# A change to a kernel

A Trainium2 kernel in Tile for eight cores. Each change is traced through the code before it is run; then its result is given, and at the end why.

## The inputs

From the reference program:

~~~python
kernel_name = 'mk_decoder_preln_d1_seqx_r8_fc4bb7'
~~~

The reference program's inputs, by name, type and shape, before any split over the cores:

~~~text
x: bfloat16 [32, 128, 128]
ctx_1024: bfloat16 [32, 77, 128]
L0_attn_Wq: bfloat16 [128, 128]
L0_attn_bq: bfloat16 [128]
L0_attn_Wk: bfloat16 [128, 128]
L0_attn_bk: bfloat16 [128]
L0_attn_Wv: bfloat16 [128, 128]
L0_attn_bv: bfloat16 [128]
L0_attn_Wo: bfloat16 [128, 128]
L0_attn_bo: bfloat16 [128]
L0_attn_m: bfloat16 [16]
L0_xattn_fm_w: bfloat16 [8, 8]
L0_xattn_fm_b: bfloat16 [8]
L0_xattn_fc_w: bfloat16 [128, 256]
L0_xattn_fc_b: bfloat16 [128]
L0_ffn_router_w: bfloat16 [16, 128]
L0_ffn_gate_up_proj: bfloat16 [16, 128, 256]
L0_ffn_down_proj: bfloat16 [16, 128, 128]
L0_ffn_shared_gate_w: bfloat16 [512, 128]
L0_ffn_shared_up_w: bfloat16 [512, 128]
L0_ffn_shared_down_w: bfloat16 [128, 512]
~~~

## The kernel

This version passes the check below. Parts that the changes do not touch are left out, as marked.

~~~python
from contextlib import ExitStack
from concourse import mybir
import concourse.bass as bass
AF = mybir.ActivationFunctionType
ALU = mybir.AluOpType
DT = mybir.dt
AX = mybir.AxisListType
F32, F16, BF16 = DT.float32, DT.float16, DT.bfloat16
B, T, D, H, K = 4, 128, 128, 16, 77
SHIFT_LN2 = 6
SH = SHIFT_LN2 * 0.6931471805599453
SSCALE = 2.0 ** (2 * SHIFT_LN2) / 128.0 ** 0.5
OFFSET = 70.0
def input_shard_spec():
    ax = ("core_a", "core_b", "hbm")
    return {"x": (ax, None, None), "ctx_1024": (ax, None, None)}
def fv(ap, dims, off=0):
    return bass.AP(ap.tensor, ap.offset + off, [ap.ap[0]] + [list(d) for d in dims])
def kernel(tc, ins, outs):
    nc = tc.nc
    ins = {k: v[:] for k, v in ins.items()}
    x, ctxi = ins["x"], ins["ctx_1024"]
    V, S, P, G = nc.vector, nc.scalar, nc.tensor, nc.gpsimd
    out = outs[0][:]
    with tc.sbuf_pool(name="cst", bufs=1) as cp, tc.sbuf_pool(name="wk", bufs=1) as wp, \
# ... lines 26 to 29 left out
        def ct(shape, dt, name):
            return cp.tile(shape, dt, name=name)
        sfx = [""]
        kept = {}
        def kt_(shape, dt, name):
            if name not in kept:
                kept[name] = ct(shape, dt, name)
            return kept[name]
        def wt(shape, dt, name, bufs=2):
            return wp.tile(shape, dt, name=name + sfx[0], bufs=1 if sfx[0] else bufs)
        def pa(shape=(128, 512), dt=F32):
            return ps.tile(list(shape), dt, name="pa", bufs=2, tag="pa")
        def pp():
            return px.tile([128, 2, 512], F32, name="pp", bufs=2, tag="pp")
        def gt(shape=(128, 512), dt=F32):
            return pf[0].tile(list(shape), dt, name="gt", bufs=2, tag="gt")
        def sb(shape=(128, 512), dt=F32):
            return pf[0].tile(list(shape), dt, name="sb", bufs=2, tag="sb")
        def switch_psum():
            early.close()
            pf.append(late.enter_context(tc.psum_pool(name="pf", bufs=1)))
        pm = pa
        xt = [ct([128, 2, D], BF16, f"xt{h}") for h in range(2)]
        wqkv = ct([128, 3 * D], BF16, "wqkv")
# ... lines 54 to 84 left out
        dma(out=wgu[:], in_=ins["L0_ffn_gate_up_proj"].rearrange("e h f -> h e f"))
        dma(out=wdn[:], in_=ins["L0_ffn_down_proj"].rearrange("e f h -> f e h"))
        ones32 = ct([128, 128], F32, "ones32")
        onesr = ct([1, 128], BF16, "onesr")
        nh = ct([128, 4], F32, "nh")
        offc = ct([128, 1], F32, "offc")
        LNN = 4.852030263919617
        nln = ct([1, 1], F32, "nln")
        warm = ct([128, 1], F32, "warm")
        identf = ct([128, 128], F32, "identf")
        idh = ct([128, 128], F16, "idh")
        idb = ct([128, 128], BF16, "idb")
        def consts():
            V.memset(nh[:], -0.5)
            V.memset(ones32[:], 1.0)
            V.memset(onesr[:], 1.0)
            V.memset(offc[:], OFFSET)
            V.memset(nln[:], -0.5 * LNN)
            G.affine_select(out=identf[:], in_=ones32[:], compare_op=ALU.is_equal, fill=0.0, base=0,
                            pattern=[[-1, 128]], channel_multiplier=1)
            for i, n in enumerate(("k", "v"), 1):
                G.dma_start(out=brow[:, i * D:(i + 1) * D], in_=ins[f"L0_attn_b{n}"].unsqueeze(0))
            dma2(out=xt[1][:], in_=xr[:, 2:4, :])
            dma2(out=fmw[:], in_=ins["L0_xattn_fm_w"])
            S.activation(warm[:], nh[:, 0:1], AF.Exp)
            dma2(out=fmb[:], in_=ins["L0_xattn_fm_b"].unsqueeze(0))
            dma2(out=mrow[:], in_=ins["L0_attn_m"].unsqueeze(0))
            V.tensor_copy(idh[:], identf[:])
            V.tensor_copy(idb[:], identf[:])
        hm8 = ct([128, H], F32, "hm8")
# ... lines 115 to 129 left out
        sgT, suT, sdT = [ct([128, 4, D], BF16, n) for n in ("sgT", "suT", "sdT")]
        def prep_pool():
            G.affine_select(out=hm8[:], in_=ones32[:, :H], compare_op=ALU.is_ge, fill=0.0, base=0,
                            pattern=[[-8, H]], channel_multiplier=1)
            G.affine_select(out=hm8[:], in_=hm8[:], compare_op=ALU.is_ge, fill=0.0, base=7,
                            pattern=[[8, H]], channel_multiplier=-1)
            for pr in range(2):
                G.affine_select(out=par8[:, pr, :], in_=ones32[:, :4], compare_op=ALU.is_ge, fill=0.0,
                                base=-16 * pr, pattern=[[-32, 4]], channel_multiplier=1)
                G.affine_select(out=par8[:, pr, :], in_=par8[:, pr, :], compare_op=ALU.is_ge, fill=0.0,
                                base=16 * pr + 15, pattern=[[32, 4]], channel_multiplier=-1)
            G.memset(mSH[:], -SH)
            G.iota(io[:], pattern=[[-1, 16]], base=16, channel_multiplier=0, allow_small_or_imprecise_dtypes=True)
        def prep_vf():
            for h in range(2):
                G.memset(vf[h][:].rearrange("p b h e -> p (b h e)"), 2.0 ** -SHIFT_LN2)
        def prep_par():
            V.tensor_reduce(par[:], par8[:], AX.X, ALU.add)
        scps = {}
        def sc_a():
            sm = ct([1, H], F32, "sm")
            S.activation(sm[:], mrow[:], AF.Tanh, scale=0.5)
            sm3 = ct([1, H], F32, "sm3")
            S.activation(sm3[:], sm[:], AF.Exp, scale=-0.5 * LNN, bias=nln[:])
            scps["sm3"] = sm3
        def sc_p():
            sm3 = scps["sm3"]
            scps[0] = pm()
            P.matmul(scps[0][:, :H], ones32[0:1, :], sm3[:], start=True, stop=True)
        def sc_b():
            hs8 = ct([128, H], F32, "hs8")
            V.tensor_tensor(hs8[:], scps[0][:, :H], hm8[:], ALU.mult)
            G.tensor_copy(maskS[:], fv(hs8[:], [(1, 16), (0, 8)]))
        fwT = ct([8, 16], BF16, "fwT")
        rep = ct([8, 128], BF16, "rep")
        brf = ct([1, 16], F32, "brf")
        def fm_t():
            fwp = scps["fw"] = pm((128, 1024), BF16)
            P.transpose(fwp[:8, :8], fmw[:], idb[:8, :8])
        def fm_a():
            fwp = scps["fw"]
            V.tensor_copy(fwT[:, 0:8], fwp[:8, :8])
            V.tensor_scalar(fwT[:, 8:16], fwp[:8, :8], -1.0, None, ALU.mult)
        def fm_g():
            G.tensor_copy(fv(rep[:], [(8, 16), (1, 8)]), fv(idb[:8, :8], [(0, 16), (1, 8)]))
            G.tensor_copy(brf[:, 0:8], fmb[:])
            G.tensor_scalar(brf[:, 8:16], fmb[:], -1.0, None, ALU.mult)
            G.tensor_copy(browf[:], fv(brf[:], [(0, 16), (1, 16)]))
        def fm_b():
            wfp = pm()
            P.matmul(wfp[:, :16], rep[:], fwT[:], start=True, stop=True, skip_group_check=True)
            P.matmul(wfp[:, 16:17], browf[:, 0:8, :].rearrange("p h e -> p (h e)"), onesr[:, 0:1], start=True, stop=True,
                     skip_group_check=True)
            V.tensor_scalar(bcol[:], wfp[:, 16:17], -SH, None, ALU.add)
            V.tensor_tensor(wf[:], fv(wfp[:], [(0, 16), (1, 16)]), fv(hm8[:], [(1, 16), (0, 16)]), ALU.mult)
        def prep_cxT():
            tp = pa((128, 1024), BF16)
            for b in range(B):
                P.transpose(tp[:, b * 78:b * 78 + 77], cx[:, b, :], idb[:K, :K])
            act_copy(cxT[:], fv(tp[:], [(78, 4), (1, 77)]))
        def prep_k(g):
            kp = pa()
            P.matmul(kp[:, :B * K], wf2[:, g * 128:(g + 1) * 128], cxT[:].rearrange("p b k -> p (b k)"),
                     start=True, stop=True)
            S.activation(kf[g][:].rearrange("p b k -> p (b k)"), kp[:, :B * K], AF.Exp, bias=bcol[:])
        def prep_kd(g):
            km = ct([128, B], F16, f"km{g}")
            V.tensor_reduce(km[:], kf[g][:], AX.X, ALU.max)
            kd = ct([128, B, K], F16, f"kd{g}")
            G.tensor_tensor(kd[:], kf[g][:], fv(km[:], [(1, B), (0, K)]), ALU.subtract)
            return kd
        def prep_kb(g, kd):
            for pr in range(2):
                V.tensor_scalar(kblk[g][:, :, pr, :], kd[:], par[:, pr:pr + 1], None, ALU.mult)
        def prep_v(b2):
            vp = pa()
            P.matmul(vp[:K, :], onesr[:, :K], fv(browf[:], [(0, 2), (1, 256)]), start=True, stop=False,
                     skip_group_check=True)
            for j in range(2):
                b = b2 * 2 + j
                P.matmul(vp[:K, j * 256:(j + 1) * 256], cxT[:, b, :], wf2, start=False, stop=(j == 1),
                         skip_group_check=True)
            S.activation(vf[b2][:, :, :, 0:16], vp[:K, :].rearrange("p (b h e) -> p b h e", b=2, h=16),
                         AF.Exp, bias=mSH[:K, :])
        def prep_fcT():
            tp = pa((128, 1024), BF16)
            for c in range(2):
                P.transpose(tp[:, c * 128:(c + 1) * 128], fcw[:, c * 128:(c + 1) * 128], idb[:])
            P.transpose(tp[:, 256:272], rwt[:], idb[:16, :16])
            S.activation(fcT[:].rearrange("p c f -> p (c f)"), tp[:, 0:256], AF.Copy)
            S.activation(rw[:], tp[:, 256:272], AF.Copy)
        def prep_sw(k, ev=None):
            src, dst, sc = ((sgw[:].rearrange("p c h -> p (c h)"), sgT, 1.0),
                            (suw[:].rearrange("p c h -> p (c h)"), suT, 1.0), (sdw[:], sdT, 1.0))[k]
            tp = sb((128, 1024), BF16) if k else pa((128, 1024), BF16)
            for c in range(4):
                P.transpose(tp[:, c * 128:(c + 1) * 128], src[:, c * 128:(c + 1) * 128], idb[:])
            (ev or act_copy)(dst[:].rearrange("p c f -> p (c f)"), tp[:, 0:512])
        R = [ps.tile([128, 2, D], F32, name=f"R{h}", bufs=1)[:] for h in range(2)]
        def ln_bn(src, name):
            st = wt([128, 2, 6], F32, name + "st")
            for j in range(2):
                V.bn_stats(st[:, j, :], src[:, j, :])
            return st
        def ln_ag(st, name):
            mv = wt([128, 2, 2], F32, name + "mv")
            for j in range(2):
                V.bn_aggr(mv[:, j, :], st[:, j, :])
            return mv
        def ln_stats(src, name):
            st = wt([128, 2, 6], F32, name + "st")
            mv = wt([128, 2, 2], F32, name + "mv")
            for j in range(2):
                V.bn_stats(st[:, j, :], src[:, j, :])
            for j in range(2):
                V.bn_aggr(mv[:, j, :], st[:, j, :])
            return mv
        def rs_pool(mv, name):
            ve = wt([128, 2], F32, name + "lv")
            V.tensor_scalar(ve[:], mv[:, :, 1], 1e-5, None, ALU.add)
            rs = wt([128, 2], F32, name + "rs")
            G.tensor_tensor(rs[:], ve[:], nh[:, :2], ALU.pow)
            return rs
        def ln_norm(src, mv, rs, name):
            xn = wt([128, 2, D], F16, name + "xn")
            for j in range(2):
                V.tensor_scalar(xn[:, j, :], src[:, j, :], mv[:, j, 0:1], rs[:, j:j + 1], ALU.subtract, ALU.mult)
            return xn
        def tposed(src, name, eng=None, o=None, tp=None):
            tp = tp or pa((128, 1024), F16)
            for j in range(2):
                P.transpose(tp[:, j * 128:(j + 1) * 128], src[:, j, :], idh[:])
            if o is None:
                o = wt([128, 256], F16, name)
            (eng or S.copy)(o[:], tp[:, :256])
            return o
        def act_copy(o, i, scale=1.0):
            S.activation(o, i, AF.Copy, scale=scale)
        qks, qTs, mms = {}, {}, {}
        def qk_bias(h):
            qks[h] = pp()
            for j in range(2):
                P.matmul(qks[h][:, j, 0:384], onesr[:], brow[:], start=True, stop=False, skip_group_check=True)
        def at_norm(h):
            mv = ln_stats(xt[h], "l1")
            return mv, rs_pool(mv, "l1")
        def at_xn(h, st):
            return ln_norm(xt[h], st[0], st[1], "l1")
        def at_T(xn):
            return tposed(xn, "xnT", act_copy)
        n2s, vvs, qkhs = {}, {}, {}
        def at_qkv(h, xnT):
            qk = qks[h]
            for j in range(2):
                P.matmul(qk[:, j, 0:384], xnT[:, j * 128:(j + 1) * 128], wqkv[:], start=False, stop=True,
                         skip_group_check=True)
            sq = wt([128, 2, 256], F32, "sq")
            S.activation(sq[:], qk[:, :, 0:256], AF.Square)
            n2s[h] = sq
        n2, rns = {}, {}
        def at_n2(h):
            n2[h] = wt([128, 64], F32, f"n2{h}")
            V.tensor_reduce(n2[h][:], n2s[h][:].rearrange("p b (h d) -> p (b h) d", d=8), AX.X, ALU.add)
        def at_rn():
            n2c, yi, rn = {}, {}, rns
            for h in range(2):
                n2c[h] = wt([128, 64], F32, f"n2c{h}")
                V.tensor_scalar(n2c[h][:], n2[h][:], 1e-24, None, ALU.max)
            for h in range(2):
                yi[h] = wt([128, 64], DT.int32, f"yi{h}")
                V.tensor_scalar(yi[h][:], n2c[h][:].bitcast(DT.int32), -0.5, 1597463007.0, ALU.mult, ALU.add)
                rn[h] = yi[h][:].bitcast(F32)
            t1, t2 = {}, {}
            for st in range(2):
                for h in range(2):
                    t1[h] = wt([128, 64], F32, f"nt1{st}{h}")
                    V.scalar_tensor_tensor(t1[h][:], n2c[h][:], -0.5, rn[h], ALU.mult, ALU.mult)
                for h in range(2):
                    t2[h] = wt([128, 64], F32, f"nt2{st}{h}")
                    V.tensor_tensor(t2[h][:], t1[h][:], rn[h], ALU.mult)
                for h in range(2):
                    r2 = wt([128, 64], F32, f"nr{st}{h}")
                    V.scalar_tensor_tensor(r2[:], t2[h][:], 1.5, rn[h], ALU.add, ALU.mult)
                    rn[h] = r2[:]
        def at_hat(h, k):
            hat = qkhs[h, k] = wt([128, 2, D], F16, f"hat{k}")
            V.tensor_tensor(hat[:].rearrange("p b (h d) -> p b h d", d=8),
                            fv(qks[h][:], [(512, 2), (8, 16), (1, 8)], off=128 * k),
                            fv(rns[h], [(32, 2), (1, 16), (0, 8)], off=16 * k), ALU.mult)
        def at_vv(h):
            vv = wt([128, 2, D], F16, "vv")
            S.activation(vv[:], qks[h][:, :, 256:384], AF.Copy)
            vvs[h] = vv
        stps = {}
        def at_S(h):
            stp = stps[h] = pa()
            for j in range(2):
                P.matmul(stp[:, j * 128:(j + 1) * 128], vvs[h][:, j, :], qkhs[h, 1][:, j, :], start=True, stop=True)
        def at_stm(h):
            stm = wt([128, 2, D], F16, "stm")
            V.tensor_tensor(stm[:], stps[h][:, :256].rearrange("p (b f) -> p b f", b=2),
                            fv(maskS[:], [(0, 2), (1, 128)]), ALU.mult)
            return stm
        def at_qT(h):
            tp = pp()[:].rearrange("p b f -> p (b f)").bitcast(F16)
            qTs[h] = tposed(qkhs[h, 0], None, act_copy, ct([128, 256], F16, f"qT{h}"), tp)
        def at_M(h, stm):
            mp = pa()
            for j in range(2):
                P.matmul(mp[:, j * 128:(j + 1) * 128], stm[:, j, :], wo[:], start=True, stop=True)
            mms[h] = ct([128, 2, D], F16, f"mm{h}")
            S.activation(mms[h][:].rearrange("p b f -> p (b f)"), mp[:, :256], AF.Copy)
        def pairs(h, dst):
            return h == 0 and dst is R[0]
        def add_pairs(b, lhs, off, rhs, start, stop, paired=False):
            for j in range(2):
                ls = fv(lhs, [(1, 64)], off=off + 64 * j) if paired else fv(lhs, [(2, 64)], off=off + j)
                P.matmul(R[0][64 * b:64 * b + 64, j, :], ls, rhs, start=start and j == 0,
                         stop=stop, skip_group_check=True)
        def x_bo(dst, h):
            if pairs(h, dst):
                for b in range(2):
                    add_pairs(b, idb[:], 0, xt[h][:, b, :], start=True, stop=False)
            else:
                P.matmul(dst, idb[:], xt[h][:], start=True, stop=False, skip_group_check=True)
            P.matmul(dst, onesr[:], fv(bo[:], [(0, 2), (1, D)]), start=False, stop=False, skip_group_check=True)
        def attn_add(dst, h):
            for j in range(2):
                if pairs(h, dst):
                    add_pairs(j, qTs[h][:], j * 128, mms[h][:, j, :], start=False, stop=True)
                    continue
                P.matmul(dst[:, j, :], qTs[h][:, j * 128:(j + 1) * 128], mms[h][:, j, :], start=False, stop=True,
                         skip_group_check=True)
        def x_fcb(h):
            P.matmul(R[h], onesr[:], fv(fcb[:], [(0, 2), (1, D)]), start=False, stop=False, skip_group_check=True)
        qf = {}
        def ln2_a(h):
            mv = ln_stats(R[h], "l2")
            return mv, rs_pool(mv, "l2")
        qps = {}
        def ln2_n(h, x1n, ev=None, then=None):
            x1T = tposed(x1n, "x1T", ev or act_copy)
            if then:
                then()
            qp = qps[h] = pa()
            for g in range(2):
                P.matmul(qp[:, g * 256:(g + 1) * 256], wf2[:, g * 128:(g + 1) * 128], x1T[:], start=True, stop=True,
                         skip_group_check=True)
        def ln2_q(h):
            qf[h] = wt([128, 2, 256], F16, "qf")
            S.activation(qf[h][:].rearrange("p g t -> p (g t)"), qps[h][:], AF.Exp, bias=bcol[:])
        pts, ovs, ohs, dcs = {}, {}, {}, {}
        def scores(b, pi, kk, shift=None):
            def q(i, g):
                qg = qf[b // 2][32 * i:32 * i + 32, g, :]
                return fv(qg, [(128, 2), (1, 64)], off=64 * b) if b < 2 else qg[:, (b - 2) * 128:(b - 1) * 128]
            sc = pp()
            for s in range(4):
                g, pr = divmod(s, 2)
                for ii in range(2):
                    i = 2 * pi + ii
                    P.matmul(sc[:K, ii, s * 128:(s + 1) * 128], kk[g][32 * i:32 * i + 32, b, pr, :],
                             q(i, g), start=(s == 0), stop=(shift is None),
                             skip_group_check=True)
            if shift is not None:
                for s in range(4):
                    for ii in range(2):
                        P.matmul(sc[:K, ii, s * 128:(s + 1) * 128], fv(shift[:], [(0, K)], off=4 * (2 * pi + ii) + s),
                                 idh[:], start=False, stop=True, skip_group_check=True)
            pts[b, pi] = wt([K, 8, 128], BF16, "pt", 4)
            if shift is None:
                S.activation(pts[b, pi][:].rearrange("p s t -> p (s t)"), sc[:K, :, :].rearrange("p i c -> p (i c)"),
                             AF.Exp, scale=SSCALE, bias=offc[:K, :])
            else:
                S.activation(pts[b, pi][:].rearrange("p s t -> p (s t)"), sc[:K, :, :].rearrange("p i c -> p (i c)"),
                             AF.Exp, scale=SSCALE)
        def xpv(b, pi):
            if pi == 0:
                ovs[b] = gt() if b == 3 else pa()
            ov = ovs[b]
            for i in (2 * pi, 2 * pi + 1):
                for s in range(4):
                    h = 8 * (s // 2) + 2 * i + s % 2
                    P.matmul(ov[:, h * 17:(h + 1) * 17], pts[b, pi][:, 4 * (i % 2) + s, :], vf[b // 2][:, b % 2, h, :],
                             start=True, stop=True, skip_group_check=True)
        def xnorm(b, part=False):
            ov = ovs[b]
            if b % 2 == 0:
                dcs[b // 2] = wt([128, 2, 16], F32, "dc")
            dc = dcs[b // 2][:, b % 2, :]
            V.tensor_scalar(dc, fv(ov[:], [(17, 16)], off=16), 1e-36, None, ALU.max)
            rc = wt([128, 16], F32, "rc")
            V.reciprocal(rc[:], dc)
            rcs[b] = rc
            if not part:
                xoh(b)
        rcs = {}
        def xoh(b):
            ov, rc = ovs[b], rcs[b]
            oh = wt([128, 16, 16], F16, "oh")
            V.tensor_tensor(oh[:], fv(ov[:], [(17, 16), (1, 16)]), fv(rc[:], [(1, 16), (0, 16)]), ALU.mult)
            ohs[b] = oh
        def xfc(b, ev=None):
            oh = ohs[b]
            ot = pa((128, 1024), F16)
            for g in range(2):
                P.transpose(ot[:, g * 128:(g + 1) * 128], oh[:, g * 8:(g + 1) * 8, :].rearrange("p h e -> p (h e)"),
                            idh[:])
            oT = wt([128, 256], F16, "oT")
            (ev or V.tensor_copy)(oT[:], ot[:, :256])
            oTs[b] = oT
        oTs = {}
        def xadd(b):
            oT = oTs[b]
            for g in range(2):
                if b < 2:
                    add_pairs(b, oT[:], g * 128, fcT[:, g, :], start=False, stop=True, paired=True)
                    continue
                P.matmul(R[b // 2][:, b % 2, :], oT[:, g * 128:(g + 1) * 128], fcT[:, g, :], start=False, stop=True,
                         skip_group_check=True)
        ck = []
        def check_m(h):
            if h == 0:
                ck.append(wt([128, 2], F32, "dm"))
            V.tensor_reduce(ck[0][:, h:h + 1], dcs[h][:].rearrange("p b e -> p (b e)"), AX.X, ALU.min)
        def check_i():
            dm = ck.pop()
            vi = wt([128, 2], F32, "vi")
            V.tensor_scalar(vi[:], dm[:], 1e-34, None, ALU.is_lt)
            ck.append(vi)
        def check_b():
            vi = ck[0]
            cp_ = gt()
            for h in range(2):
                P.matmul(cp_[:1, 0:1], vi[:, h:h + 1], ones32[:, 0:1], start=(h == 0), stop=(h == 1))
            fl = wt([1, 1], DT.int32, "fl")
            V.tensor_scalar(fl[:], cp_[:1, 0:1], 1.0, None, ALU.min)
            return fl
        def redo(fl):
            cnt = nc.values_load(fl[0:1, 0:1], min_val=0, max_val=1)
            with tc.If(cnt > 0):
# ... lines 471 to 484 left out
                with tc.For_i(0, B) as b:
# ... lines 486 to 504 left out
                    for pi in range(2):
                        sc = [gt(), gt()]
                        for s in range(4):
                            g, pr = divmod(s, 2)
                            for ii in range(2):
                                i = 2 * pi + ii
                                P.matmul(sc[ii][:K, s * 128:(s + 1) * 128], kt[g][32 * i:32 * i + 32, pr, :],
                                         q[32 * i:32 * i + 32, g, :], start=(s == 0), stop=False, skip_group_check=True)
                        for s in range(4):
                            for ii in range(2):
                                P.matmul(sc[ii][:K, s * 128:(s + 1) * 128],
                                         fv(negm[:], [(0, K)], off=4 * (2 * pi + ii) + s),
                                         idh[:], start=False, stop=True, skip_group_check=True)
                        pt = wt([K, 8, 128], BF16, "pt")
                        for ii in range(2):
                            S.activation(pt[:, 4 * ii:4 * ii + 4, :].rearrange("p s t -> p (s t)"), sc[ii][:K, :],
                                         AF.Exp, scale=SSCALE)
                        for k in range(8):
                            i, s = 2 * pi + k // 4, k % 4
                            h = 8 * (s // 2) + 2 * i + s % 2
                            P.matmul(ov[:, h * 17:(h + 1) * 17], pt[:, k, :], v[:, h * 17:(h + 1) * 17],
                                     start=True, stop=True, skip_group_check=True)
                    rc = wt([128, 16], F32, "rc")
                    V.reciprocal(rc[:], fv(ov[:], [(17, 16)], off=16))
                    oh = wt([128, 16, 16], F16, "oh")
                    V.tensor_tensor(oh[:], fv(ov[:], [(17, 16), (1, 16)]), fv(rc[:], [(1, 16), (0, 16)]), ALU.mult)
                    ot = pa((128, 1024), F16)
                    for g in range(2):
                        P.transpose(ot[:, g * 128:(g + 1) * 128],
                                    oh[:, g * 8:(g + 1) * 8, :].rearrange("p h e -> p (h e)"), idh[:])
                    V.tensor_copy(oa[:, bass.ds(b, 1), :].rearrange("p b e -> p (b e)"), ot[:, :256])
                for b in range(B):
                    for g in range(2):
                        if b < 2:
                            add_pairs(b, oa[:], b * 256 + g * 128, fcT[:, g, :], start=False, stop=True,
                                      paired=True)
                            continue
                        P.matmul(R[b // 2][:, b % 2, :], oa[:, b, g * 128:(g + 1) * 128], fcT[:, g, :], start=False,
                                 stop=True, skip_group_check=True)
                f_ln(0)
                f_n(0)
                f_T(0)
                f_lg(0)
                f_route(0)
                f_bc(0)
                f_shgu(0, 0)
                f_shgu(0, 1)
                sfx[0] = ""
        F = [{}, {}]
        def f_ln(h):
            mv = ln_stats(R[h], "l3")
            F[h]["st"] = (mv, rs_pool(mv, "l3"))
        def f_n(h):
            F[h]["hn"] = ln_norm(R[h], *F[h]["st"], "l3")
        def f_T(h):
            F[h]["hT"] = tposed(F[h]["hn"], "hT", act_copy, kt_([128, 256], F16, f"hT{h}"),
                                gt((128, 1024), F16) if h == 0 else None)
        def f_lg(h):
            hT = F[h]["hT"]
            lg = gt() if h == 0 else pa()
            for j in range(2):
                P.matmul(lg[:, j * 16:(j + 1) * 16], hT[:, j * 128:(j + 1) * 128], rw[:], start=True, stop=True,
                         skip_group_check=True)
            F[h]["lg"] = lg
        def f_route(h, hooks=()):
            hooks = list(hooks)
            def hook():
                if hooks:
                    hooks.pop(0)()
            lgv = F[h]["lg"][:, :32].rearrange("p (b e) -> p b e", e=16)
            mx = wt([128, 2], F32, "mx")
            V.tensor_reduce(mx[:], lgv, AX.X, ALU.max)
            hook()
            th = wt([128, 2], F32, "th")
            S.activation(th[:], mx[:], AF.Tanh, scale=0.5)
            ei = wt([128, 2, 16], F32, "ei")
            for j in range(2):
                V.scalar_tensor_tensor(ei[:, j, :], lgv[:, j, :], mx[:, j:j + 1], io[:], ALU.is_equal, ALU.mult)
            hook()
            es = wt([128, 4], F16, "es")
            V.tensor_reduce(es[:, 0:2], ei[:], AX.X, ALU.max)
            V.tensor_scalar(es[:, 2:4], th[:], 0.5, 0.5, ALU.mult, ALU.add)
            hook()
            F[h]["es"] = es
        def f_bc(h):
            es = F[h]["es"]
            ep = gt() if h == 0 else pa()
            for j in range(4):
                P.matmul(ep[:, j * 128:(j + 1) * 128], fv(es[:], [(0, 128)], off=j), idh[:], start=(j == 0), stop=True,
                         skip_group_check=True)
            eb = kt_([128, 256], F16, f"eb{h}")
            S.activation(eb[:], ep[:, :256], AF.Copy)
            F[h]["eb"] = eb
            hsT = F[h]["hsT"] = kt_([128, 256], F16, f"hsT{h}")
            V.tensor_tensor(hsT[:], F[h]["hT"][:], ep[:, 256:512], ALU.mult)
            if "mk" not in F[h]:
                F[h]["mk"] = [(wt([128, 3, 256], F16, f"mk{q}"), wt([128, 256], F16, f"mp{q}")) for q in range(4)]
        def f_mask(h, q):
            m3, m1 = F[h]["mk"][q]
            eb = F[h]["eb"]
            V.tensor_scalar(m1[:], eb[:], float(13 - 4 * q), None, ALU.is_equal)
            for k in range(3):
                V.tensor_scalar(m3[:, k, :], eb[:], float(16 - 4 * q - k), None, ALU.is_equal)
        def masked(h, q, src, dt, name):
            m3, m1 = F[h]["mk"][q]
            x3, x1_ = wt([128, 3, 256], dt, name + "3", 4), wt([128, 256], dt, name + "1", 4)
            G.tensor_tensor(x1_[:], m1[:], src[:], ALU.mult)
            V.tensor_tensor(x3[:], m3[:], fv(src[:], [(0, 3), (1, 256)]), ALU.mult)
            return [x3[:, k, :] for k in range(3)] + [x1_[:]]
        def f_gu(h):
            F[h]["gu"] = [gt() for _ in range(h + 1)]
        def f_xm(h, q):
            F[h]["xe", q] = masked(h, q, F[h]["hsT"], F16, "xe")
        def f_xe(h, q, part=(0, 1, 2, 3)):
            xe, gu = F[h]["xe", q], F[h]["gu"]
            if h == 1:
                ks = [(k, t) for k in (0, 1, 2, 3) for t in range(2)] if q < 3 else [(k, t) for t in range(2) for k in range(4)]
                for k, t in ks:
                    e = 4 * q + k
                    for j in range(2):
                        P.matmul(gu[t][:, j * 128:(j + 1) * 128], wgu[:, e, j * 128:(j + 1) * 128],
                                 xe[k][:, t * 128:(t + 1) * 128], start=(e == 0 and j == 0), stop=(e == 15),
                                 skip_group_check=True)
                return
            gu = gu[0]
            for i in part:
                k = (3, 0, 1, 2)[i]
                e = 4 * q + k
                for j in range(2):
                    P.matmul(gu[:, j * 256:(j + 1) * 256], wgu[:, e, j * 128:(j + 1) * 128], xe[k],
                             start=(q == 0 and i == 0 and j == 0), stop=(q == 3 and i == 3), skip_group_check=True)
        def glu_act(g, u, shape, name):
            sl, uc = [wt(shape, BF16, name + t, 4) for t in "su"]
            S.activation(sl[:], g, AF.Silu)
            S.activation(uc[:], u, AF.Copy)
            return sl, uc
        def glu_mul(su, shape, name, eng):
            hh = wt(shape, BF16, name + "h", 8)
            eng.tensor_tensor(hh[:], su[0][:], su[1][:], ALU.mult)
            return hh
        def f_shgu(h, c, bank=None):
            hT = F[h]["hT"]
            if ("sg", c) not in F[h]:
                F[h]["sg", c] = (bank or sb)()
            sg = F[h]["sg", c]
            for j, w in ((0, sgT), (1, suT)):
                P.matmul(sg[:, j * 256:(j + 1) * 256], w[:, c, :], hT[:], start=True, stop=True,
                         skip_group_check=True)
        def f_sha(h, c):
            sg = F[h]["sg", c]
            F[h]["sa", c] = glu_act(sg[:, 0:256], sg[:, 256:512], [128, 256], "sh")
        def f_shm(h, c, eng):
            F[h]["sh", c] = glu_mul(F[h]["sa", c], [128, 256], "sh", eng)
        def f_shd(h, c):
            hh = F[h]["sh", c]
            for j in range(2):
                P.matmul(R[h][:, j, :], hh[:, j * 128:(j + 1) * 128], sdT[:, c, :], start=False,
                         stop=False, skip_group_check=True)
        def f_ga(h):
            gu = F[h]["gu"][0]
            F[h]["ga"] = glu_act(gu[:, 0:256], gu[:, 256:512], [128, 256], "rh")
        def f_gm(h):
            F[h]["rh"] = glu_mul(F[h]["ga"], [128, 256], "rh", V)
        def f_hm(h, q):
            F[h]["he", q] = masked(h, q, F[h]["rh"], BF16, "he")
        def f_he(h, q):
            he = F[h]["he", q]
            for k in range(4):
                e = 4 * q + k
                for j in range(2):
                    P.matmul(R[h][:, j, :], he[k][:, j * 128:(j + 1) * 128], wdn[:, e, :], start=False,
                             stop=(e == 15), skip_group_check=True)
        last = {}
        def f_split():
            last["r"] = wt([128, D], F32, "rres", 1)
            V.tensor_copy(last["r"][:], R[1][:, 1, :])
            last["acc"] = sb()
        def f_shd1(c, j):
            o = R[1][:, 0, :] if j == 0 else last["acc"][:, :D]
            P.matmul(o, F[1]["sh", c][:, j * 128:(j + 1) * 128], sdT[:, c, :], start=(j == 1 and c == 0), stop=False,
                     skip_group_check=True)
        def f_glu1(j):
            gu = F[1]["gu"][j]
            sl, rh = wt([128, 128], BF16, "rs1"), wt([128, 128], BF16, "rh1")
            S.activation(sl[:], gu[:, 0:128], AF.Silu)
            V.tensor_tensor(rh[:], gu[:, 128:256], sl[:], ALU.mult)
            F[1]["rh", j] = rh
        def f_hm1(q, j):
            m3, m1 = F[1]["mk"][q]
            rh = F[1]["rh", j]
            x3, x1_ = wt([128, 3, 128], BF16, "hx3", 8), wt([128, 128], BF16, "hx1", 8)
            cols = slice(j * 128, (j + 1) * 128)
            (G if q < 3 - 2 * j else V).tensor_tensor(x1_[:], m1[:, cols], rh[:], ALU.mult)
            V.tensor_tensor(x3[:], m3[:, :, cols], fv(rh[:], [(0, 3), (1, 128)]), ALU.mult)
            F[1]["hx", q, j] = [x3[:, k, :] for k in range(3)] + [x1_[:]]
        def f_he1(q, j):
            o = R[1][:, 0, :] if j == 0 else last["acc"][:, :D]
            for k, he in enumerate(F[1]["hx", q, j]):
                e = 4 * q + k
                P.matmul(o, he, wdn[:, e, :], start=False, stop=(e == 15), skip_group_check=True)
        def gather(y, name, nb):
            every = ct([128, 8, nb, D], BF16, name)
            with tc.collective(replica_groups=[list(range(8))], shared_outs=[every[:]], sems=1) as cc:
                (recv,) = cc.sems
                cc.remote_dma_broadcast_einops(every[:].rearrange("p r b f -> p r (b f)"),
                                               y[:].rearrange("p b f -> p (b f)"), remote_sem=recv,
                                               repeat="R p f -> S p R f")
                cc.wait_inc(recv, 16, acquire=[every[:]])
            return every
        ov_ = out.rearrange("(r b) t f -> t r b f", r=8)
        def f_y0():
            last["y"] = wt([128, 2, D], BF16, "y")
            S.activation(last["y"][:], R[0], AF.Copy)
        def f_out0():
            every = gather(last["y"], "every0", 2)
            nc.sync.dma_start(out=out.rearrange("(r n b) (q j) f -> n (b q) r (j f)", r=8, n=2, j=2)[0],
                              in_=every[:].rearrange("p r j f -> p r (j f)"))
        def f_y1(j):
            y = last["y", j] = wt([128, 1, D], BF16, f"y1{j}")
            if j == 0:
                S.activation(y[:, 0, :], R[1][:, 0, :], AF.Copy)
            else:
                V.tensor_tensor(y[:, 0, :], last["acc"][:, :D], last["r"][:], ALU.add)
        def f_out1(j):
            every = gather(last["y", j], f"every1{j}", 1)
            nc.sync.dma_start(out=ov_[:, :, 2 + j, :], in_=every[:, :, 0, :])
        ET = mybir.EngineType
        with tc.manual_schedule(engines={ET.PE, ET.Activation, ET.DVE, ET.Pool}):
# ... lines 733 to 745 left out
            fm_t()
            at_qkv(0, T0)
            fm_a()
            fm_b()
            at_qkv(1, T1)
            at_n2(0)
            at_n2(1)
            prep_cxT()
            x_bo(R[0], 0)
            sc_a()
            prep_k(0)
            prep_k(1)
            sc_p()
            x_bo(R[1], 1)
            at_rn()
            sc_b()
            at_vv(0)
            at_vv(1)
            prep_v(0)
            at_hat(0, 1)
            at_S(0)
            at_hat(1, 1)
            at_S(1)
            st0 = at_stm(0)
            at_M(0, st0)
            at_hat(0, 0)
            at_qT(0)
            st1 = at_stm(1)
            at_M(1, st1)
            at_hat(1, 0)
            attn_add(R[0], 0)
# ... lines 777 to 780 left out
            prep_sw(0)
            prep_v(1)
            kd1 = prep_kd(1)
            b1 = ln_bn(R[1], "l2")
            x10 = ln_norm(R[0], *m0, "l2")
            mv1 = ln_ag(b1, "l2")
            m1 = (mv1, rs_pool(mv1, "l2"))
            prep_kb(0, kd0)
            ln2_n(0, x10, None, prep_fcT)
            ln2_q(0)
            prep_kb(1, kd1)
            x11 = ln_norm(R[1], *m1, "l2")
            x_fcb(0)
            scores(0, 0, kblk)
# ... lines 795 to 797 left out
            xpv(0, 0)
            ln2_q(1)
            scores(1, 1, kblk)
            xpv(0, 1)
            xnorm(0)
            scores(2, 0, kblk)
            xpv(1, 0)
            xfc(0)
            xpv(1, 1)
            scores(2, 1, kblk)
            xnorm(1)
            scores(3, 0, kblk)
            xadd(0)
            xfc(1)
            scores(3, 1, kblk)
            xadd(1)
            xpv(2, 0)
            x_fcb(1)
            xpv(2, 1)
            f_ln(0)
            switch_psum()
            xpv(3, 0)
            xpv(3, 1)
            xnorm(2, True)
            f_n(0)
            f_T(0)
            xnorm(3, True)
            xoh(2)
            prep_sw(1)
            f_lg(0)
            xfc(2, act_copy)
            xoh(3)
            f_shgu(0, 0)
            f_route(0, [lambda: check_m(0), lambda: check_m(1), check_i])
            xadd(2)
            xfc(3, V.tensor_copy)
            fl = check_b()
            f_bc(0)
            xadd(3)
            f_shgu(0, 1)
        redo(fl)
        with tc.manual_schedule(engines={ET.PE, ET.Activation, ET.DVE, ET.Pool}):
            f_shgu(0, 2, gt)
            f_shgu(0, 3, pa)
            f_gu(0)
            f_mask(0, 0)
            f_xm(0, 0)
            f_xe(0, 0)
            for c in range(4):
                f_sha(0, c)
            f_shm(0, 0, G)
            f_ln(1)
            f_mask(0, 1)
            f_xm(0, 1)
            f_shm(0, 1, G)
            f_n(1)
            prep_sw(2)
            f_xe(0, 1, (1, 2))
            f_T(1)
            f_xe(0, 1, (3, 0))
            f_mask(0, 2)
            f_xm(0, 2)
            f_lg(1)
            f_xe(0, 2)
            f_shm(0, 2, G)
            f_mask(0, 3)
            f_xm(0, 3)
            f_route(1)
            f_shm(0, 3, G)
            f_xe(0, 3, (0, 1))
            f_bc(1)
            f_xe(0, 3, (2, 3))
            f_shgu(1, 0)
            f_shgu(1, 1)
            f_shd(0, 0)
            f_shd(0, 1)
            f_mask(1, 0)
            f_xm(1, 0)
            f_ga(0)
            f_gm(0)
            f_gu(1)
            f_xe(1, 0)
            f_sha(1, 0)
            f_sha(1, 1)
            f_hm(0, 0)
            f_shd(0, 2)
            f_shd(0, 3)
            f_he(0, 0)
            f_hm(0, 1)
            f_he(0, 1)
            f_hm(0, 2)
            f_he(0, 2)
            f_hm(0, 3)
            f_he(0, 3)
            f_mask(1, 1)
            f_xm(1, 1)
            f_y0()
            f_out0()
            f_xe(1, 1)
            f_mask(1, 2)
            f_xm(1, 2)
            f_xe(1, 2)
            f_mask(1, 3)
            f_xm(1, 3)
            for c in range(2):
                f_shm(1, c, G)
            f_split()
            f_xe(1, 3)
            f_glu1(0)
            f_glu1(1)
            f_shgu(1, 2)
            f_shgu(1, 3, pa)
            f_sha(1, 2)
            f_sha(1, 3)
            for c in range(2):
                f_shd1(c, 0)
                f_shd1(c, 1)
            for q in range(4):
                f_hm1(q, 0)
                f_he1(q, 0)
                if q == 2:
                    for c in range(2, 4):
                        f_shm(1, c, V)
                        f_shd1(c, 0)
                        f_shd1(c, 1)
            f_y1(0)
            f_hm1(0, 1)
            f_he1(0, 1)
            f_out1(0)
            for q in range(1, 4):
                f_hm1(q, 1)
                f_he1(q, 1)
            f_y1(1)
            f_out1(1)
~~~

## The check

Each version is built for the chip and then run in the instruction-level simulator with its race detector on. The run must end, and the outputs must be finite and agree with the reference within bounds. A version can fail by a data race, a semaphore race, a deadlock, NaN or inf, wrong values, a read of memory that it has not written, or a refusal by the build. The simulator fills memory that was never written with NaN and refuses most reads of bytes that still belong to an earlier tile. Tile gives a tile its slot at its first write; tiles of one tag take their slots in the order in which the code first writes them, while other ready work may be reordered; a deadlock over slots is found when the kernel is built.

## Change 1, to the kernel above

~~~diff
--- before.py
+++ after.py
@@ -94,6 +94,8 @@
         identf = ct([128, 128], F32, "identf")
         idh = ct([128, 128], F16, "idh")
         idb = ct([128, 128], BF16, "idb")
+        nex = ct([128, 4], F32, "nex")
+        one = ct([128, 1], F32, "one")
         def consts():
             V.memset(nh[:], -0.5)
             V.memset(ones32[:], 1.0)
@@ -139,6 +141,8 @@
                 G.affine_select(out=par8[:, pr, :], in_=par8[:, pr, :], compare_op=ALU.is_ge, fill=0.0,
                                 base=16 * pr + 15, pattern=[[32, 4]], channel_multiplier=-1)
             G.memset(mSH[:], -SH)
+            G.memset(one[:], 1.0)
+            G.iota(nex[:], pattern=[[4, 4]], base=-13, channel_multiplier=0, allow_small_or_imprecise_dtypes=True)
             G.iota(io[:], pattern=[[-1, 16]], base=16, channel_multiplier=0, allow_small_or_imprecise_dtypes=True)
         def prep_vf():
             for h in range(2):
@@ -412,12 +416,14 @@
                     h = 8 * (s // 2) + 2 * i + s % 2
                     P.matmul(ov[:, h * 17:(h + 1) * 17], pts[b, pi][:, 4 * (i % 2) + s, :], vf[b // 2][:, b % 2, h, :],
                              start=True, stop=True, skip_group_check=True)
-        def xnorm(b, part=False):
+        def xnorm(b, part=False, hooks=()):
             ov = ovs[b]
             if b % 2 == 0:
                 dcs[b // 2] = wt([128, 2, 16], F32, "dc")
             dc = dcs[b // 2][:, b % 2, :]
             V.tensor_scalar(dc, fv(ov[:], [(17, 16)], off=16), 1e-36, None, ALU.max)
+            for hk in hooks:
+                hk()
             rc = wt([128, 16], F32, "rc")
             V.reciprocal(rc[:], dc)
             rcs[b] = rc
@@ -549,6 +555,12 @@
                 f_bc(0)
                 f_shgu(0, 0)
                 f_shgu(0, 1)
+                keep = F[1]["st"]
+                f_ln(1)
+                for a, b in zip(keep, F[1]["st"]):
+                    V.tensor_copy(a[:], b[:])
+                F[1]["st"] = keep
+                S.activation(warm[:], nh[:, 0:1], AF.Silu)
                 sfx[0] = ""
         F = [{}, {}]
         def f_ln(h):
@@ -556,6 +568,14 @@
             F[h]["st"] = (mv, rs_pool(mv, "l3"))
         def f_n(h):
             F[h]["hn"] = ln_norm(R[h], *F[h]["st"], "l3")
+        def f_na(h):
+            mv, rs = F[h]["st"]
+            nm = wt([128, 2], F32, "l3nm")
+            G.tensor_tensor(nm[:], mv[:, :, 0], rs[:], ALU.mult)
+            G.tensor_scalar(nm[:], nm[:], -1.0, None, ALU.mult)
+            xn = F[h]["hn"] = wt([128, 2, D], F16, "l3xn")
+            for j in range(2):
+                S.activation(xn[:, j, :], R[h][:, j, :], AF.Identity, scale=rs[:, j:j + 1], bias=nm[:, j:j + 1])
         def f_T(h):
             F[h]["hT"] = tposed(F[h]["hn"], "hT", act_copy, kt_([128, 256], F16, f"hT{h}"),
                                 gt((128, 1024), F16) if h == 0 else None)
@@ -581,28 +601,33 @@
             for j in range(2):
                 V.scalar_tensor_tensor(ei[:, j, :], lgv[:, j, :], mx[:, j:j + 1], io[:], ALU.is_equal, ALU.mult)
             hook()
-            es = wt([128, 4], F16, "es")
-            V.tensor_reduce(es[:, 0:2], ei[:], AX.X, ALU.max)
-            V.tensor_scalar(es[:, 2:4], th[:], 0.5, 0.5, ALU.mult, ALU.add)
+            es, scr = wt([128, 2], F16, "es"), wt([128, 2], F16, "scr")
+            V.tensor_scalar(scr[:], th[:], 0.5, 0.5, ALU.mult, ALU.add)
+            V.tensor_reduce(es[:], ei[:], AX.X, ALU.max)
             hook()
-            F[h]["es"] = es
+            F[h]["es"], F[h]["scr"] = es, scr
         def f_bc(h):
-            es = F[h]["es"]
-            ep = gt() if h == 0 else pa()
-            for j in range(4):
-                P.matmul(ep[:, j * 128:(j + 1) * 128], fv(es[:], [(0, 128)], off=j), idh[:], start=(j == 0), stop=True,
-                         skip_group_check=True)
+            ep, sp = gt() if h == 0 else pa(), pa()
+            for o, src in ((ep, F[h]["es"]), (sp, F[h]["scr"])):
+                for j in range(2):
+                    P.matmul(o[:, j * 128:(j + 1) * 128], fv(src[:], [(0, 128)], off=j), idh[:], start=True, stop=True,
+                             skip_group_check=True)
             eb = kt_([128, 256], F16, f"eb{h}")
             S.activation(eb[:], ep[:, :256], AF.Copy)
             F[h]["eb"] = eb
             hsT = F[h]["hsT"] = kt_([128, 256], F16, f"hsT{h}")
-            V.tensor_tensor(hsT[:], F[h]["hT"][:], ep[:, 256:512], ALU.mult)
+            V.tensor_tensor(hsT[:], F[h]["hT"][:], sp[:, :256], ALU.mult)
             if "mk" not in F[h]:
                 F[h]["mk"] = [(wt([128, 3, 256], F16, f"mk{q}"), wt([128, 256], F16, f"mp{q}")) for q in range(4)]
-        def f_mask(h, q):
+        def f_mask(h, q, on_act=False):
             m3, m1 = F[h]["mk"][q]
             eb = F[h]["eb"]
-            V.tensor_scalar(m1[:], eb[:], float(13 - 4 * q), None, ALU.is_equal)
+            if on_act:
+                sq = wt([128, 256], F16, "msq")
+                S.activation(sq[:], eb[:], AF.Square, bias=nex[:, q:q + 1])
+                S.activation(m1[:], sq[:], AF.Relu, scale=-1.0, bias=one[:])
+            else:
+                V.tensor_scalar(m1[:], eb[:], float(13 - 4 * q), None, ALU.is_equal)
             for k in range(3):
                 V.tensor_scalar(m3[:, k, :], eb[:], float(16 - 4 * q - k), None, ALU.is_equal)
         def masked(h, q, src, dt, name):
@@ -632,7 +657,7 @@
                 e = 4 * q + k
                 for j in range(2):
                     P.matmul(gu[:, j * 256:(j + 1) * 256], wgu[:, e, j * 128:(j + 1) * 128], xe[k],
-                             start=(q == 0 and i == 0 and j == 0), stop=(q == 3 and i == 3), skip_group_check=True)
+                             start=(q == 0 and i == part[0] and j == 0), stop=(q == 3 and i == part[-1]), skip_group_check=True)
         def glu_act(g, u, shape, name):
             sl, uc = [wt(shape, BF16, name + t, 4) for t in "su"]
             S.activation(sl[:], g, AF.Silu)
@@ -677,7 +702,7 @@
         last = {}
         def f_split():
             last["r"] = wt([128, D], F32, "rres", 1)
-            V.tensor_copy(last["r"][:], R[1][:, 1, :])
+            S.activation(last["r"][:], R[1][:, 1, :], AF.Copy)
             last["acc"] = sb()
         def f_shd1(c, j):
             o = R[1][:, 0, :] if j == 0 else last["acc"][:, :D]
@@ -755,13 +780,13 @@
             sc_a()
             prep_k(0)
             prep_k(1)
+            at_vv(0)
+            at_vv(1)
+            prep_v(0)
             sc_p()
             x_bo(R[1], 1)
             at_rn()
             sc_b()
-            at_vv(0)
-            at_vv(1)
-            prep_v(0)
             at_hat(0, 1)
             at_S(0)
             at_hat(1, 1)
@@ -807,79 +832,84 @@
             scores(2, 1, kblk)
             xnorm(1)
             scores(3, 0, kblk)
+            xfc(1)
             xadd(0)
-            xfc(1)
+            xadd(1)
             scores(3, 1, kblk)
-            xadd(1)
             xpv(2, 0)
             x_fcb(1)
             xpv(2, 1)
             f_ln(0)
+            S.activation(warm[:], nh[:, 0:1], AF.Silu)
             switch_psum()
             xpv(3, 0)
             xpv(3, 1)
             xnorm(2, True)
             f_n(0)
             f_T(0)
-            xnorm(3, True)
-            xoh(2)
+            xnorm(3, True, [lambda: check_m(0), lambda: check_m(1)])
+            check_i()
+            xoh(3)
             prep_sw(1)
             f_lg(0)
+            xfc(3, act_copy)
+            fl = check_b()
+            xoh(2)
+            f_route(0)
+            xadd(3)
             xfc(2, act_copy)
-            xoh(3)
             f_shgu(0, 0)
-            f_route(0, [lambda: check_m(0), lambda: check_m(1), check_i])
+            f_bc(0)
             xadd(2)
-            xfc(3, V.tensor_copy)
-            fl = check_b()
-            f_bc(0)
-            xadd(3)
+            f_ln(1)
             f_shgu(0, 1)
         redo(fl)
         with tc.manual_schedule(engines={ET.PE, ET.Activation, ET.DVE, ET.Pool}):
             f_shgu(0, 2, gt)
             f_shgu(0, 3, pa)
             f_gu(0)
+            f_na(1)
+            f_T(1)
             f_mask(0, 0)
             f_xm(0, 0)
-            f_xe(0, 0)
+            f_xe(0, 0, (1, 2, 3, 0))
             for c in range(4):
                 f_sha(0, c)
+                if c == 1:
+                    f_lg(1)
             f_shm(0, 0, G)
-            f_ln(1)
             f_mask(0, 1)
             f_xm(0, 1)
+            f_xe(0, 1, (1, 2, 3, 0))
             f_shm(0, 1, G)
-            f_n(1)
+            f_mask(0, 2, True)
+            f_xm(0, 2)
+            f_xe(0, 2, (1, 2, 3, 0))
+            f_shm(0, 2, G)
+            f_route(1)
+            f_bc(1)
             prep_sw(2)
-            f_xe(0, 1, (1, 2))
-            f_T(1)
-            f_xe(0, 1, (3, 0))
-            f_mask(0, 2)
-            f_xm(0, 2)
-            f_lg(1)
-            f_xe(0, 2)
-            f_shm(0, 2, G)
-            f_mask(0, 3)
+            f_mask(0, 3, True)
             f_xm(0, 3)
-            f_route(1)
             f_shm(0, 3, G)
-            f_xe(0, 3, (0, 1))
-            f_bc(1)
-            f_xe(0, 3, (2, 3))
             f_shgu(1, 0)
             f_shgu(1, 1)
+            f_sha(1, 0)
+            f_sha(1, 1)
             f_shd(0, 0)
             f_shd(0, 1)
+            f_xe(0, 3, (1, 2, 3, 0))
             f_mask(1, 0)
             f_xm(1, 0)
             f_ga(0)
             f_gm(0)
             f_gu(1)
             f_xe(1, 0)
-            f_sha(1, 0)
-            f_sha(1, 1)
             f_hm(0, 0)
+            f_shgu(1, 2)
+            f_shgu(1, 3)
+            f_sha(1, 2)
+            f_sha(1, 3)
             f_shd(0, 2)
             f_shd(0, 3)
             f_he(0, 0)
@@ -889,37 +919,33 @@
             f_he(0, 2)
             f_hm(0, 3)
             f_he(0, 3)
-            f_mask(1, 1)
+            f_mask(1, 1, True)
             f_xm(1, 1)
             f_y0()
+            f_shm(1, 0, G)
             f_out0()
             f_xe(1, 1)
-            f_mask(1, 2)
+            f_mask(1, 2, True)
             f_xm(1, 2)
+            f_shm(1, 1, G)
             f_xe(1, 2)
-            f_mask(1, 3)
+            f_mask(1, 3, True)
             f_xm(1, 3)
-            for c in range(2):
-                f_shm(1, c, G)
+            f_shm(1, 2, V)
+            f_shm(1, 3, V)
             f_split()
             f_xe(1, 3)
             f_glu1(0)
+            f_hm1(0, 0)
+            f_hm1(1, 0)
             f_glu1(1)
-            f_shgu(1, 2)
-            f_shgu(1, 3, pa)
-            f_sha(1, 2)
-            f_sha(1, 3)
-            for c in range(2):
+            f_hm1(2, 0)
+            f_hm1(3, 0)
+            for c in range(4):
                 f_shd1(c, 0)
                 f_shd1(c, 1)
             for q in range(4):
-                f_hm1(q, 0)
                 f_he1(q, 0)
-                if q == 2:
-                    for c in range(2, 4):
-                        f_shm(1, c, V)
-                        f_shd1(c, 0)
-                        f_shd1(c, 1)
             f_y1(0)
             f_hm1(0, 1)
             f_he1(0, 1)
~~~

### Trace

1. The hunks in order.
 - New SBUF tiles `nex` [128,4] and `one` [128,1], both F32, written in `prep_pool` by `G.iota` and `G.memset`.
 - `xnorm` gains `hooks`, called between the `dc` write and the reciprocal.
 - `redo` gains `f_ln(1)`, copies into the kept `F[1]["st"]`, and a Silu on `warm`.
 - New `f_na`: norm on ACT, tags `l3nm`, `l3xn`.
 - `f_route` splits `es` into `es` and `scr`. `f_bc` uses two PSUM tiles, `ep` and `sp` (`pa`). `f_mask` has an ACT form, tag `msq`.
 - `f_xe` start and stop follow `part`. `f_split` copies on ACT.
 - Schedule: `at_vv`/`prep_v(0)` earlier; `xfc(1)` before `xadd(0)`; b=3 finished before b=2; `check_b` before `f_route(0)`; `f_ln(1)` before `redo`; block two reordered in `pa`, `gt`, `sb`.

2. New constants. `pattern=[[4, 4]], base=-13` gives -13, -9, -5, -1, which is -(13-4q) for q=0..3. `prep_pool` is called in lines left out. `prep_v(0)` reads `mSH`, which only `prep_pool` writes, and no printed line of the first block calls it, so the call lies in lines 733 to 745. `nex` and `one` are therefore written well before `f_mask(0, 2, True)`.

3. ACT mask. `sq = (eb + nex[q])^2`, with `eb` an integer 1..16. The largest square is (16-1)^2 = 225, exact in F16. `Relu(1 - sq)` is 1 at equality; otherwise sq >= 1 gives 0. If an `eb` were 0, the square is at most 169. This equals `is_equal`. The operands are SBUF tiles with [128,1] F32 biases, a form the Trainium skill gives for ACTIVATE. `sq` is read on the same engine; Tile orders it.

4. `f_na`. `nm = mean*rs`, then `*-1`, both on Pool with SBUF operands only. Identity yields rs*x - mean*rs, the same norm. Pool never touches PSUM here; ACT reads `R[1]`, which it may.

5. `f_xe` with (1,2,3,0): k runs 0,1,2,3. At q=0, i=1, j=0 start is true and clears the bank; j=1 writes columns 256..511 without start, finds clear bits and overwrites. At q=3 the stop falls on i=0, the last. All four q calls pass the same `part`, so exactly one start occurs. Closed.

6. `f_bc`: `ep, sp = gt() if h == 0 else pa(), pa()` parses as a pair. Both matmuls of each tile have start=True. The second clears bits but not data, as the Trainium skill's PSUM page states, and neither half accumulates, so columns 0..127 survive. `fv(src[:], [(0,128)], off=j)` on a two-column tile takes column j. `hsT` now reads `sp[:, :256]`, fully written.

7. Prelude. Tag `pa` order becomes cxT, kp0, kp1, vp, scps, stp0. vp needs kp0 or cxT free; both are emptied by ACT earlier. scps needs kp1 free, also emptied by an earlier Exp. stp0 needs vp (emptied by the Exp in `prep_v(0)`) or scps (`sc_b`, before). `at_vv` reads columns 256:384 of `qks`, written by `at_qkv` earlier. `vf` must be filled by `prep_vf` before `prep_v(0)`; no printed line between new and old place calls it, so its order is unaffected.

8. Tail of block one, `pa`. ovs0 A, ovs1 B, ot(0) in A, ot(1) in the free slot, ovs2 E in one, ot(3) F in the other. Could F wait on ovs2, which `xoh(2)` frees only after `fl` on DVE, while `fl` needs `check_b` on PE behind `xfc(3)`? That would be a cycle. Between ot(1) and ot(3) the only `pa` tile is ovs2: `f_T(0)`, `f_lg(0)` and ovs3 take `gt`, `prep_sw(1)` takes `sb`. ot(1) is emptied by `xfc(1)` on DVE before, so F has its slot without E. No cycle. ot(2) follows `xoh(2)`, and `sp` follows ot(3)'s ACT copy.

9. Same place, `gt`: ovs3, f_T tile, lg, cp_, ep. lg is still live when cp_ is first written, since `f_route(0)` comes later. ovs3 is freed by `xoh(3)`, placed ahead of `f_lg(0)`, and the transposed tile by the copy to `hT`. Those two slots serve lg and cp_. ep waits on the `fl` read or on the lg reads, both ahead on DVE. Closed.

10. Hooks: `dc` for b=3 is written before `check_m(1)`, which reads all of `dcs[1]`; b=2 was written in `xnorm(2, True)`. `check_i` follows and supplies `vi` to `check_b`. ACT order is xfc(3) copy, Tanh, xfc(2) copy, eb; DVE order is fl, xoh(2), mx, ei, scr, es. Tanh needs mx and scr needs Tanh: no loop.

11. `f_ln(1)` comes after `xadd(3)` and `xadd(2)`, so `R[1]` is complete for the ordinary path. If `redo` runs it adds into `R[1]`, making the old statistics stale; the added `f_ln(1)` follows those adds and copies mv and rs into the kept tiles. Inside, the suffixed tags have bufs=1: `l3mv` and `l3rs` of `f_ln(0)` are last read by `f_n(0)`, ahead of it. `F[1]["st"]` is restored, so `f_na` reads the tiles both paths write. `redo` is partly left out; nothing is concluded from its hidden lines.

12. Block two, `pa`: sg(0,3), f_T(1), lg(1), ep, sp. lg(1) takes f_T's slot, whose copy makes the `hT` it needs. ep takes sg(0,3)'s slot after `f_sha(0,3)`; sp takes lg's after `f_route(1)`. Even if lg(1) waited for `f_sha(0,3)`, that ACT work depends only on earlier matmuls.

13. `sb`: sg(0,0), sg(0,1), prep_sw(2), sg(1,0), sg(1,1), sg(1,2), sg(1,3), acc. Each before acc is emptied by ACT: `f_sha(1,0)`, `f_sha(1,1)` now stand before `f_shgu(1,2)`, `f_shgu(1,3)`, and `f_sha(1,2)` before acc's first write. `gt`: sg(0,2), gu0, then two gu of h=1, freed by `f_sha(0,2)` and `f_ga(0)`, both before `f_xe(1, 0)`.

14. SBUF rings. `shs`/`shu` have 4: `f_sha(1,c)` needs `f_shm(0,c)`, all four earlier in the code. `shh` has 8 for 8 tiles. `hx3`/`hx1` have 8 for 8; four being live before `f_he1` is fine. `rs1`/`rh1` have 2 for 2. `xe3` has 4, and xe(1,0) needs xe(0,0), read long before. Space growth is about 1.3 KiB; the total cannot be formed.

15. Final accumulation. `f_split` copies `R[1][:, 1, :]` before anything of h=1 is added. acc starts at `f_shd1(0, 1)`, then c=1..3, then `f_he1(q,1)` without start. `f_shm(1, 2, V)` and (1,3) precede `f_shd1`. All four `f_he1(q,0)` precede `f_y1(0)`. Each gather still follows its y; the collective's count of 16 is untouched.

16. No step leaves a fault. The riskiest new access is `xfc(3)`'s `pa` tile taken while ovs2 is live, because `fl` now stands before `xoh(2)`; it is closed by `xfc(1)`'s `V.tensor_copy`, which frees the other slot. Next is the conditional rewrite of `F[1]["st"]`, closed by `V.tensor_copy(a[:], b[:])`. The forecast is a pass, with residual doubt in the hidden lines of `redo`.

Verdict before the run: it passes the check (chance of passing: 85 in 100).

### Result

The version passed the check.

## Why change 1 passed

A near version read memory that it had not written, or went out of bounds:

~~~text
concourse.bass_interp.WorkerFailure: Worker process crashed during simulation: 1 (exit code 1), 2 (exit code 1), 3 (exit code 1), 4 (exit code 1), 5 (exit code 1), 6 (exit code 1), 7 (exit code 1), 8 (exit code 1)
Worker 1 raised RuntimeError: Attempt to read data for psum tensor gt_987 (id: 67) accessed memory that's potentially conflicting with
- gt_692 (line 45, id: 43)
(The other workers' errors are in this exception's `raised`, and on stderr.)
~~~

From that version to this one:

~~~diff
--- before.py
+++ after.py
@@ -658,5 +658,5 @@
                 for j in range(2):
                     P.matmul(gu[:, j * 256:(j + 1) * 256], wgu[:, e, j * 128:(j + 1) * 128], xe[k],
-                             start=(q == 0 and i == 0 and j == 0), stop=(q == 3 and i == 3), skip_group_check=True)
+                             start=(q == 0 and i == part[0] and j == 0), stop=(q == 3 and i == part[-1]), skip_group_check=True)
         def glu_act(g, u, shape, name):
             sl, uc = [wt(shape, BF16, name + t, 4) for t in "su"]
~~~

The change makes every `f_xe(0, q, ...)` call use `(1, 2, 3, 0)`, so `gu` for h=0 first receives i=1 (k=0, expert 0). Whichever matmul runs first must carry start. In code, `start=(q == 0 and i == part[0] and j == 0)` gives it to i=1, j=0. Columns 256 to 511 then find clear bits at j=1 and overwrite; everything later accumulates, and `stop` falls on i=0 at q=3, the last.

The near version kept `i == 0`. There i=1, 2 and 3 came first and without start, in a bank an earlier `gt` tile had used. A matmul without start adds to, and so reads, bytes whose written-bits are still set, and the simulator refused that read. The message says this: a read for `gt_987` conflicts with `gt_692`. `gt_987` is this `gu`: the versions differ only in this flag pair, and only the matmuls into this tile carry it.

The rule is on the Trainium skill's PSUM page: a matmul without `first_mm` adds where the bit is set. By that page, the near version's late start at i=0 would also clear the bits and overwrite, so experts 0, 1 and 2 would be lost on a chip (not run). The old `stop` could matter less: the page says `last_mm` has no observable effect.

Before the change, `f_xe(0, 0)` ran i=0 first, which matched `i == 0`.

The trace in hindsight. Step 5 decided it: it walked the order k=0, 1, 2, 3, found start on i=1 and exactly one start. Step 16 instead named the `pa` slot of `xfc(3)` as the riskiest access; the near version's failure shows the start flag was at least as fragile.

Step 14 is somewhat high with "about 1.3 KiB": from the printed shapes the growth is 1024 (`msq`, two slots) + 16 (`nex`) + 4 (`one`) + 16 (`l3nm`) bytes, `es` and `scr` cancelling, or 1060 bytes a partition before padding; with each slot padded to 32 bytes, `scr` included, it is 1248.

Step 2 rests on left-out lines for the call of `prep_pool`, and step 11 for the start of `redo`. The pass settles that the build finds no slot deadlock; it does not show that the `redo` arm ran.

To carry over. When a change reorders the matmuls that accumulate into one PSUM tile, check that the start flag follows the matmul now issued first in that bank, not a fixed loop index.
